# A change to a kernel

A Trainium2 kernel in raw Bass. Each change is traced through the code before it is run; then its result is given, and at the end why.

## The inputs

The reference program's inputs, by name, type and shape:

~~~text
r_dense_features: float32 [2048, 128]
ids: int32 [2048, 26]
tbl_0: float32 [1250, 128]
tbl_1: float32 [12500, 128]
tbl_2: float32 [1250, 128]
tbl_3: float32 [1250, 128]
tbl_4: float32 [125000, 128]
tbl_5: float32 [1250, 128]
tbl_6: float32 [1000, 128]
tbl_7: float32 [1000, 128]
tbl_8: float32 [1250, 128]
tbl_9: float32 [1000, 128]
tbl_10: float32 [12500, 128]
tbl_11: float32 [12500, 128]
tbl_12: float32 [1000, 128]
tbl_13: float32 [1250, 128]
tbl_14: float32 [1000, 128]
tbl_15: float32 [1000, 128]
tbl_16: float32 [1250, 128]
tbl_17: float32 [1000, 128]
tbl_18: float32 [1000, 128]
tbl_19: float32 [1250, 128]
tbl_20: float32 [1000, 128]
tbl_21: float32 [1000, 128]
tbl_22: float32 [12500, 128]
tbl_23: float32 [1250, 128]
tbl_24: float32 [12500, 128]
tbl_25: float32 [12500, 128]
W_top1: float32 [479, 512]
b_top1: float32 [512]
W_top2: float32 [512, 256]
b_top2: float32 [256]
W_top3: float32 [256, 1]
~~~

## The kernel

This version passes the check below.

~~~python
import concourse.bass as bass
from concourse import mybir
from contextlib import ExitStack
BATCH = 2048
DIM = 128
TABLE_ROWS = [1250, 12500, 1250, 1250, 125000, 1250, 1000, 1000, 1250, 1000, 12500, 12500, 1000,
              1250, 1000, 1000, 1250, 1000, 1000, 1250, 1000, 1000, 12500, 1250, 12500, 12500]
N_TABLES = len(TABLE_ROWS)
FEATURES = N_TABLES + 1
HIDDEN1 = 512
HIDDEN2 = 256
TILE = 128
N_TILES = BATCH // TILE
SLOTS = 2
GROUPS = N_TILES // SLOTS
GCOLS = SLOTS * TILE
N_ONEHOT = 7
SMALL = min(TABLE_ROWS)
ONEHOT_TABLES = [f for f in range(N_TABLES) if TABLE_ROWS[f] == SMALL][:N_ONEHOT]
GATHERED_TABLES = [f for f in range(N_TABLES) if f not in ONEHOT_TABLES]
N_GATHERED = len(GATHERED_TABLES)
TABLE_ORDER = GATHERED_TABLES + ONEHOT_TABLES
SPLIT = N_GATHERED + 1
OH_ROWS = 8
OH_PARTS = SMALL // OH_ROWS
OH_PER_BANK = 512 // GCOLS
OH_BANKS = -(-N_ONEHOT // OH_PER_BANK)
PER_BANK = 512 // TILE
T_BATCHES = -(-SPLIT // PER_BANK)
T_USES = OH_BANKS + SLOTS * T_BATCHES
assert T_USES % 2 == 0
ROWS = 32
PACK = 128 // ROWS
GMM = TILE // PACK
CHUNK = 8
CHUNKS = GMM // CHUNK
PAIR_G = FEATURES - 1
PAIRS = FEATURES * (FEATURES - 1) // 2
PAIR_KT = -(-PAIRS // 128)
KT1 = PAIR_KT + 1
M1 = HIDDEN1 // 128
M2 = HIDDEN2 // 128
UNIT = OH_ROWS * DIM
W1_UNITS = KT1 * HIDDEN1 // UNIT
UNITS = N_ONEHOT + W1_UNITS + M1 * HIDDEN2 // UNIT
STAGES = PAIR_G * GCOLS // UNIT
def pair_moves():
    moves, row = [], 0
    for f in range(FEATURES - 1):
        g = f
        while g < PAIR_G:
            n = min(PAIR_G - g, 128 - row % 128)
            moves.append((f, g, n, row // 128, row % 128))
            g += n
            row += n
    return moves
MOVES = pair_moves()
def w1_rows():
    place = [0] + [f + 1 for f in TABLE_ORDER]
    start = [f * (2 * FEATURES - f - 1) // 2 for f in range(FEATURES)]
    rows = []
    for i in range(FEATURES):
        for j in range(i + 1, FEATURES):
            f, g = sorted((place[i], place[j]))
            rows.append(start[f] + g - f - 1)
    unused = [0] * (PAIR_KT * 128 - PAIRS)
    return rows + unused + list(range(PAIRS, PAIRS + DIM))
def copies_before(n, bank):
    return (n + 1 - bank) // 2
def build(nc, dense, dense_t, ids, tables, w1, b1, w2, b2, w3, out):
    fp32 = mybir.dt.float32
    fp32r = mybir.dt.float32r
    i32 = mybir.dt.int32
    ALU = mybir.AluOpType
    ACT = mybir.ActivationFunctionType
    dense_v = dense.rearrange("(p t) d -> p t d", t=N_TILES)
    ids_v = ids.rearrange("(p t) f -> p (t f)", t=N_TILES)
    out_v = out.rearrange("(p t) o -> p (t o)", t=N_TILES)
    ctx = ExitStack()
    with ctx:
        def sb(name, shape, dt=fp32):
            return ctx.enter_context(nc.sbuf_tensor(name, shape, dt))
        def pb(name, shape):
            return ctx.enter_context(nc.psum_tensor(name, shape, fp32))
        def sem(name):
            return ctx.enter_context(nc.semaphore(name))
        ids_all = sb("ids_all", [128, N_TILES * N_TABLES], i32)
        ids_tile = sb("ids_tile", [128, SLOTS, N_GATHERED], i32)
        ids_cast = sb("ids_cast", [128, SLOTS, N_ONEHOT], fp32r)
        emb = sb("emb", [128, SLOTS, N_GATHERED, DIM])
        dns = sb("dns", [128, SLOTS, DIM])
        featT = sb("featT", [128, SLOTS, TILE, ROWS])
        gram_all = sb("gram", [128, PAIR_G * GCOLS])
        gram = gram_all[0:PAIR_G, :].rearrange("f (g n) -> f g n", g=PAIR_G)
        stage = gram_all[:, 0:STAGES * UNIT].rearrange("p (i n) -> p i n", i=STAGES)
        table_high = sb("table_high", [OH_PARTS, N_ONEHOT, OH_ROWS * DIM], fp32r)
        table_low = sb("table_low", [OH_PARTS, N_ONEHOT, OH_ROWS * DIM], fp32r)
        row_id_int = sb("row_id_int", [128, OH_ROWS], i32)
        row_id = sb("row_id", [128, OH_ROWS])
        onehot = sb("onehot", [128, 2, OH_ROWS, GCOLS], fp32r)
        x1 = sb("x1", [128, KT1, GCOLS])
        x1_high = sb("x1_high", [128, KT1, GCOLS], fp32r)
        x1_low = sb("x1_low", [128, KT1, GCOLS], fp32r)
        h1 = sb("h1", [128, 2, GCOLS])
        h1_high = sb("h1_high", [128, M1, GCOLS], fp32r)
        h1_low = sb("h1_low", [128, M1, GCOLS], fp32r)
        h2 = sb("h2", [128, M2, GCOLS])
        y = sb("y", [128, N_TILES])
        w1_high = sb("w1_high", [128, KT1, HIDDEN1], fp32r)
        w1_low = sb("w1_low", [128, KT1, HIDDEN1], fp32r)
        w2_high = sb("w2_high", [128, M1, HIDDEN2], fp32r)
        w2_low = sb("w2_low", [128, M1, HIDDEN2], fp32r)
        w3_sb = sb("w3_sb", [128, M2])
        b1_sb = sb("b1_sb", [128, M1])
        b2_sb = sb("b2_sb", [128, M2])
        ident = sb("ident", [128, 128])
        ident_r = sb("ident_r", [128, 128], fp32r)
        ps_t = [pb(f"ps_t{i}", [128, PER_BANK * TILE]) for i in range(2)]
        ps_g = [pb(f"ps_g{i}", [128, CHUNK, 128]) for i in range(2)]
        ps_m = [pb(f"ps_m{i}", [128, 512]) for i in range(2)]
        ids_loaded = sem("ids_loaded")
        ids_copied = sem("ids_copied")
        pool_passed = sem("pool_passed")
        sp_passed = sem("sp_passed")
        gathered = [sem(f"gathered{b}") for b in range(SLOTS)]
        dense_loaded = [sem(f"dense_loaded{b}") for b in range(SLOTS)]
        biases_loaded = sem("biases_loaded")
        ident_ready = sem("ident_ready")
        pads_zeroed = sem("pads_zeroed")
        row_ids_made = sem("row_ids_made")
        setup_done = sem("setup_done")
        unit_loaded = [sem(f"unit_loaded{i}") for i in range(UNITS)]
        unit_high = sem("unit_high")
        unit_low = sem("unit_low")
        ids_casted = sem("ids_casted")
        ids_spread = sem("ids_spread")
        onehot_made = sem("onehot_made")
        onehot_used = sem("onehot_used")
        transposed = sem("transposed")
        bank_copied = [sem(f"bank_copied{i}") for i in range(2)]
        gram_made = sem("gram_made")
        gram_copied = sem("gram_copied")
        pairs_packed = sem("pairs_packed")
        dense_packed = sem("dense_packed")
        x1_high_made = sem("x1_high_made")
        x1_low_made = sem("x1_low_made")
        h1_made = sem("h1_made")
        h1_copied = sem("h1_copied")
        h1_low_made = sem("h1_low_made")
        h2_made = sem("h2_made")
        h2_copied = sem("h2_copied")
        y_made = sem("y_made")
        y_copied = sem("y_copied")
        out_stored = sem("out_stored")
        def features(f, n):
            return featT[:, :, :, f:f + n].rearrange("d b s f -> d f b s")
        def transposed_batch(b, i):
            n = OH_BANKS + b * T_BATCHES + i
            k = min(PER_BANK, SPLIT - i * PER_BANK)
            src = ps_t[n % 2][:, 0:k * TILE].rearrange("d (f s) -> d f s", f=k)
            return n, src, features(i * PER_BANK, k)[:, :, b, :]
        x1_tiles = [(128, 0, PAIR_KT - 1), (PAIRS - (PAIR_KT - 1) * 128, PAIR_KT - 1, PAIR_KT), (128, PAIR_KT, KT1)]
        w1_half = KT1 // W1_UNITS
        def unit(u):
            if u < N_ONEHOT:
                src = tables[ONEHOT_TABLES[u]].rearrange("(p k) d -> p k d", k=OH_ROWS)
                return src, table_high[:, u, :], table_low[:, u, :]
            if u < N_ONEHOT + W1_UNITS:
                k = (u - N_ONEHOT) * w1_half
                src = w1.rearrange("(k p) n -> p k n", p=128)[:, k:k + w1_half, :]
                return src, w1_high[:, k:k + w1_half, :], w1_low[:, k:k + w1_half, :]
            return w2.rearrange("(k p) n -> p k n", p=128), w2_high[:, :, :], w2_low[:, :, :]
        def staged(u, like):
            room = stage[0:like.shape[0], u % STAGES, :]
            return room if len(like.shape) == 2 else room.rearrange("p (k n) -> p k n", k=like.shape[1])
        block = ctx.enter_context(nc.Block())
        @block.sync
        def _(sp):
            def load_dense(t, b):
                sp.dma_start(dns[:, b, :], dense_v[:, bass.ds(t, 1), :]).then_inc(dense_loaded[b], 16)
            def pack_x1(q, first=False):
                if not first:
                    sp.wait_ge(x1_high_made, q)
                    sp.sem_inc(sp_passed)
                    sp.wait_ge(x1_low_made, q)
                    sp.sem_inc(sp_passed)
                sp.dma_start(x1[:, PAIR_KT, :], dense_t[:, bass.ds(q * GCOLS, GCOLS)]).then_inc(dense_packed, 16)
                sp.wait_ge(gram_copied, SLOTS * CHUNKS * (q + 1))
                sp.sem_inc(sp_passed)
                for f, g, n, kt, row in MOVES:
                    sp.dma_start(x1[row:row + n, kt, :], gram[f:f + 1, g:g + n, :]).then_inc(pairs_packed, 16)
            def next_dense(q):
                for b in range(SLOTS):
                    sp.wait_ge(transposed, T_BATCHES * (SLOTS * q + b + 1))
                    sp.sem_inc(sp_passed)
                    load_dense(SLOTS * (q + 1) + b, b)
            def load_unit(u):
                src, high, _ = unit(u)
                sp.dma_start(staged(u, src), src).then_inc(unit_loaded[u], 16)
            sp.dma_start(ids_all[:, :], ids_v).then_inc(ids_loaded, 16)
            for b in range(SLOTS):
                load_dense(b, b)
            for u in range(UNITS):
                if u >= STAGES:
                    sp.wait_ge(unit_high, u - STAGES + 1)
                    sp.wait_ge(unit_low, u - STAGES + 1)
                load_unit(u)
            next_dense(0)
            sp.wait_ge(setup_done, 4)
            pack_x1(0, first=True)
            with sp.Fori(1, GROUPS - 1) as q:
                next_dense(q)
                pack_x1(q)
            pack_x1(GROUPS - 1)
            sp.wait_ge(y_copied, GROUPS)
            sp.dma_start(out_v, y[:, :]).then_inc(out_stored, 16)
            sp.wait_ge(out_stored, 16)
        @block.gpsimd
        def _(pool):
            pool.memset(ident[:, :], 0.0).then_inc(ident_ready, 1)
            pool.wait_ge(ident_ready, 1)
            pool.affine_select(out=ident[:, :], in_=ident[:, :], compare_op=ALU.not_equal, fill=1.0,
                               base=0, pattern=[[-1, 128]], channel_multiplier=1).then_inc(ident_ready, 1)
            pool.iota(row_id_int[:, :], pattern=[[1, OH_ROWS]], base=0, channel_multiplier=OH_ROWS).then_inc(row_ids_made, 1)
            def gather(q, b, first=False):
                t = SLOTS * q + b
                if not first:
                    pool.wait_ge(transposed, T_BATCHES * (t - SLOTS + 1))
                    pool.sem_inc(pool_passed)
                pool.tensor_copy(ids_tile[:, b, :], ids_all[:, bass.ds(t * N_TABLES, N_GATHERED)]).then_inc(ids_copied, 1)
                pool.wait_ge(ids_copied, t + 1)
                pool.sem_inc(pool_passed)
                for f in range(N_GATHERED):
                    pool.indirect_dma_start(
                        out=emb[:, b, f, :], out_offset=None, in_=tables[GATHERED_TABLES[f]][:, :],
                        in_offset=bass.IndirectOffsetOnAxis(ap=ids_tile[:, b, f:f + 1], axis=0),
                    ).then_inc(gathered[b], 16)
            pool.wait_ge(ids_loaded, 16)
            for b in range(SLOTS):
                gather(0, b, first=True)
            with pool.Fori(1, GROUPS) as q:
                for b in range(SLOTS):
                    gather(q, b)
        @block.tensor
        def _(pe):
            def spread_ids(i):
                for b in range(SLOTS):
                    last = nc.tensor.matmul(ps_m[i % 2][:, b * TILE:(b + 1) * TILE],
                                            ids_cast[:, b, i:i + 1].to_broadcast([128, 128]), ident_r[:, :],
                                            start=True, stop=True)
                last.then_inc(ids_spread, 1)
            def spread_first_ids(q):
                pe.wait_ge(ids_casted, q + 1)
                for i in range(2):
                    spread_ids(i)
            def bank_free(q, n):
                pe.wait_ge(bank_copied[n % 2], T_USES // 2 * q + n // 2)
            def onehot_products(q, first=False):
                for i in range(N_ONEHOT):
                    j, k = i // OH_PER_BANK, i % OH_PER_BANK
                    pe.wait_ge(onehot_made, N_ONEHOT * q + i + 1)
                    if first:
                        pe.wait_ge(unit_high, i + 1)
                        pe.wait_ge(unit_low, i + 1)
                    if k == 0 and not (first and j < 2):
                        bank_free(q, j)
                    for r in range(OH_ROWS):
                        for part in (table_high, table_low):
                            last = nc.tensor.matmul(
                                ps_t[j % 2][:, k * GCOLS:(k + 1) * GCOLS], part[:, i, r * DIM:(r + 1) * DIM],
                                onehot[0:OH_PARTS, i % 2, r, :], start=(r == 0 and part is table_high),
                                stop=(r == OH_ROWS - 1 and part is table_low))
                    last.then_inc(onehot_used, 1)
                    if i + 2 < N_ONEHOT:
                        spread_ids(i + 2)
            def transposes(q, b):
                pe.wait_ge(gathered[b], 16 * N_GATHERED * (q + 1))
                pe.wait_ge(dense_loaded[b], 16 * (q + 1))
                for i in range(T_BATCHES):
                    n = OH_BANKS + b * T_BATCHES + i
                    bank_free(q, n)
                    for k in range(min(PER_BANK, SPLIT - i * PER_BANK)):
                        f = i * PER_BANK + k
                        src = dns[:, b, :] if f == 0 else emb[:, b, f - 1, :]
                        last = nc.tensor.transpose(ps_t[n % 2][:, k * TILE:(k + 1) * TILE], src, ident[:, :])
                    last.then_inc(transposed, 1)
            def features_ready(q, b):
                for bank in range(2):
                    n = copies_before(OH_BANKS + T_BATCHES * (b + 1), bank)
                    pe.wait_ge(bank_copied[bank], T_USES // 2 * q + n)
            def gram_chunk(q, b, c, first=False):
                n = b * CHUNKS + c
                if not (first and n < 2):
                    pe.wait_ge(gram_copied, SLOTS * CHUNKS * q + n - 1)
                for k in range(CHUNK):
                    s = (c * CHUNK + k) * PACK
                    last = nc.tensor.matmul(ps_g[n % 2][:, k, 0:PACK * PAIR_G], featT[:, b, s:s + PACK, :],
                                            featT[:, b, s:s + PACK, 1:FEATURES], start=True, stop=True)
                last.then_inc(gram_made, 1)
            def split_products(out, w_high, w_low, x_high, x_low, first, final):
                nc.tensor.matmul(out, w_high, x_high, start=first, stop=False)
                nc.tensor.matmul(out, w_high, x_low, start=False, stop=False)
                return nc.tensor.matmul(out, w_low, x_high, start=False, stop=final)
            def layer1(q):
                pe.wait_ge(x1_high_made, q + 1)
                pe.wait_ge(x1_low_made, q + 1)
                for m in range(M1):
                    if m >= 2:
                        pe.wait_ge(h1_copied, M1 * q + m - 1)
                    for kt in range(KT1):
                        n = min(128, PAIRS - kt * 128) if kt < PAIR_KT else 128
                        cols = slice(m * 128, (m + 1) * 128)
                        last = split_products(ps_m[m % 2][:, 0:GCOLS], w1_high[0:n, kt, cols], w1_low[0:n, kt, cols],
                                              x1_high[0:n, kt, :], x1_low[0:n, kt, :], kt == 0, kt == KT1 - 1)
                    last.then_inc(h1_made, 1)
            def layer2(q):
                pe.wait_ge(h1_copied, M1 * (q + 1))
                pe.wait_ge(h1_low_made, M1 * (q + 1))
                for m in range(M2):
                    for kt in range(M1):
                        cols = slice(m * 128, (m + 1) * 128)
                        last = split_products(ps_m[m % 2][:, 0:GCOLS], w2_high[:, kt, cols], w2_low[:, kt, cols],
                                              h1_high[:, kt, :], h1_low[:, kt, :], kt == 0, kt == M1 - 1)
                    last.then_inc(h2_made, 1)
            def layer3(q):
                pe.wait_ge(h2_copied, M2 * (q + 1))
                for b in range(SLOTS):
                    for kt in range(M2):
                        last = nc.tensor.matmul(ps_t[0][:, b:b + 1], h2[:, kt, b * TILE:(b + 1) * TILE],
                                                w3_sb[:, kt:kt + 1], start=(kt == 0), stop=(kt == M2 - 1))
                last.then_inc(y_made, 1)
            pe.wait_ge(ident_ready, 2)
            pe.wait_ge(setup_done, 3)
            spread_first_ids(0)
            onehot_products(0, first=True)
            transposes(0, 0)
            features_ready(0, 0)
            for c in range(CHUNKS):
                gram_chunk(0, 0, c, first=True)
            transposes(0, 1)
            features_ready(0, 1)
            gram_chunk(0, 1, 0)
            spread_first_ids(1)
            for c in range(1, CHUNKS):
                gram_chunk(0, 1, c)
            pe.wait_ge(unit_high, UNITS)
            pe.wait_ge(unit_low, UNITS)
            with pe.Fori(1, GROUPS - 1) as q:
                onehot_products(q)
                transposes(q, 0)
                features_ready(q, 0)
                for c in range(CHUNKS):
                    gram_chunk(q, 0, c)
                layer1(q - 1)
                transposes(q, 1)
                layer2(q - 1)
                features_ready(q, 1)
                gram_chunk(q, 1, 0)
                layer3(q - 1)
                spread_first_ids(q + 1)
                for c in range(1, CHUNKS):
                    gram_chunk(q, 1, c)
                pe.wait_ge(y_copied, q)
            q = GROUPS - 1
            onehot_products(q)
            transposes(q, 0)
            features_ready(q, 0)
            for c in range(CHUNKS):
                gram_chunk(q, 0, c)
            layer1(q - 1)
            transposes(q, 1)
            layer2(q - 1)
            features_ready(q, 1)
            gram_chunk(q, 1, 0)
            layer3(q - 1)
            for c in range(1, CHUNKS):
                gram_chunk(q, 1, c)
            layer1(q)
            layer2(q)
            pe.wait_ge(y_copied, q)
            layer3(q)
        @block.vector
        def _(dve):
            def cast_ids(q):
                src = ids_all[:, bass.ds(q * SLOTS * N_TABLES, SLOTS * N_TABLES)].rearrange("p (b f) -> p b f", b=SLOTS)
                nc.vector.tensor_copy(ids_cast[:, :, :], src[:, :, N_GATHERED:N_TABLES]).then_inc(ids_casted, 1)
            def make_onehot(q, i):
                dve.wait_ge(ids_spread, N_ONEHOT * q + i + 1)
                if i >= 2:
                    dve.wait_ge(onehot_used, N_ONEHOT * q + i - 1)
                elif not (isinstance(q, int) and q == 0):
                    dve.wait_ge(onehot_used, N_ONEHOT * (q - 1) + (N_ONEHOT - 1 - i) // 2 * 2 + i + 1)
                nc.vector.tensor_tensor(
                    onehot[:, i % 2, :, :], ps_m[i % 2][:, 0:GCOLS].unsqueeze(1).to_broadcast([128, OH_ROWS, GCOLS]),
                    row_id[:, :].unsqueeze(2).to_broadcast([128, OH_ROWS, GCOLS]), ALU.is_equal).then_inc(onehot_made, 1)
            def copy_transposes(q, b, i):
                n, src, dst = transposed_batch(b, i)
                if n % 2 == 0:
                    dve.wait_ge(transposed, SLOTS * T_BATCHES * q + b * T_BATCHES + i + 1)
                    nc.vector.tensor_copy(dst, src).then_inc(bank_copied[0], 1)
            def split_x1(q):
                dve.wait_ge(x1_high_made, q + 1)
                for p, k0, k1 in x1_tiles:
                    last = nc.vector.tensor_sub(x1_low[0:p, k0:k1, :], x1[0:p, k0:k1, :],
                                                x1_high[0:p, k0:k1, :].bitcast(fp32))
                last.then_inc(x1_low_made, 1)
            def split_h1(q, m):
                dve.wait_ge(h1_copied, M1 * q + m + 1)
                nc.vector.tensor_sub(h1_low[:, m, :], h1[:, m % 2, :],
                                     h1_high[:, m, :].bitcast(fp32)).then_inc(h1_low_made, 1)
            def group(q, mlp=True, following=True):
                for i in range(2, N_ONEHOT):
                    make_onehot(q, i)
                if following:
                    cast_ids(q + 1)
                for i in range(T_BATCHES):
                    copy_transposes(q, 0, i)
                if mlp:
                    split_x1(q - 1)
                    for m in range(M1 - 1):
                        split_h1(q - 1, m)
                for i in range(T_BATCHES):
                    copy_transposes(q, 1, i)
                    if i == 1 and mlp:
                        split_h1(q - 1, M1 - 1)
                if following:
                    for i in range(2):
                        make_onehot(q + 1, i)
            nc.vector.memset(featT[:, :, :, FEATURES:ROWS], 0.0).then_inc(setup_done, 1)
            dve.wait_ge(row_ids_made, 1)
            nc.vector.tensor_copy(row_id[:, :], row_id_int[:, :]).then_inc(setup_done, 1)
            dve.wait_ge(ident_ready, 2)
            nc.vector.tensor_copy(ident_r[:, :], ident[:, :]).then_inc(setup_done, 1)
            nc.vector.memset(x1[:, PAIR_KT - 1, :], 0.0).then_inc(setup_done, 1)
            dve.wait_ge(ids_loaded, 16)
            dve.wait_ge(setup_done, 4)
            cast_ids(0)
            for i in range(2):
                make_onehot(0, i)
            for u in range(UNITS):
                dve.wait_ge(unit_high, u + 1)
                _, high, low = unit(u)
                nc.vector.tensor_sub(low, staged(u, low), high.bitcast(fp32)).then_inc(unit_low, 1)
            group(0, mlp=False)
            with dve.Fori(1, GROUPS - 1) as q:
                group(q)
            group(GROUPS - 1, following=False)
            split_x1(GROUPS - 1)
            for m in range(M1):
                split_h1(GROUPS - 1, m)
        @block.scalar
        def _(act):
            with nc.allow_non_contiguous_dma(reason="768 bias values, once"):
                act.dma_start(b1_sb[:, :], b1.rearrange("(m p) -> p m", p=128)).then_inc(biases_loaded, 16)
                act.dma_start(b2_sb[:, :], b2.rearrange("(m p) -> p m", p=128)).then_inc(biases_loaded, 16)
                act.dma_start(w3_sb[:, :], w3.rearrange("(m p) o -> p (m o)", p=128)).then_inc(biases_loaded, 16)
            for u in range(UNITS):
                act.wait_ge(unit_loaded[u], 16)
                _, high, _ = unit(u)
                nc.scalar.activation(high, staged(u, high), ACT.Copy).then_inc(unit_high, 1)
            def copy_products(q):
                for j in range(OH_BANKS):
                    k = min(OH_PER_BANK, N_ONEHOT - OH_PER_BANK * j)
                    act.wait_ge(onehot_used, N_ONEHOT * q + OH_PER_BANK * j + k)
                    nc.scalar.activation(
                        features(SPLIT + OH_PER_BANK * j, k),
                        ps_t[j % 2][:, 0:k * GCOLS].rearrange("d (f b s) -> d f b s", f=k, b=SLOTS),
                        ACT.Copy).then_inc(bank_copied[j % 2], 1)
            def copy_transposes(q, b):
                for i in range(T_BATCHES):
                    n, src, dst = transposed_batch(b, i)
                    if n % 2 == 1:
                        act.wait_ge(transposed, SLOTS * T_BATCHES * q + b * T_BATCHES + i + 1)
                        nc.scalar.activation(dst, src, ACT.Copy).then_inc(bank_copied[1], 1)
            def copy_gram(q, b, c):
                n = b * CHUNKS + c
                act.wait_ge(gram_made, SLOTS * CHUNKS * q + n + 1)
                cols = gram[:, :, b * TILE + c * CHUNK * PACK:b * TILE + (c + 1) * CHUNK * PACK]
                cols = cols.rearrange("f g (k s) -> f s k g", s=PACK)
                for s in range(PACK):
                    last = nc.scalar.activation(
                        cols[:, s, :, :], ps_g[n % 2][s * ROWS:s * ROWS + PAIR_G, :, s * PAIR_G:(s + 1) * PAIR_G],
                        ACT.Copy)
                last.then_inc(gram_copied, 1)
            def split_x1(q):
                act.wait_ge(dense_packed, 16 * (q + 1))
                act.wait_ge(pairs_packed, 16 * len(MOVES) * (q + 1))
                for p, k0, k1 in x1_tiles:
                    last = nc.scalar.activation(x1_high[0:p, k0:k1, :], x1[0:p, k0:k1, :], ACT.Copy)
                last.then_inc(x1_high_made, 1)
            def relu1(q, first=False):
                for m in range(M1):
                    act.wait_ge(h1_made, M1 * q + m + 1)
                    if not (first and m < 2):
                        act.wait_ge(h1_low_made, M1 * q + m - 1)
                    nc.scalar.activation(h1[:, m % 2, :], ps_m[m % 2][:, 0:GCOLS], ACT.Relu, bias=b1_sb[:, m:m + 1])
                    nc.scalar.activation(h1_high[:, m, :], ps_m[m % 2][:, 0:GCOLS], ACT.Relu,
                                         bias=b1_sb[:, m:m + 1]).then_inc(h1_copied, 1)
            def relu2(q):
                for m in range(M2):
                    act.wait_ge(h2_made, M2 * q + m + 1)
                    nc.scalar.activation(h2[:, m, :], ps_m[m % 2][:, 0:GCOLS], ACT.Relu,
                                         bias=b2_sb[:, m:m + 1]).then_inc(h2_copied, 1)
            def copy_scores(q):
                act.wait_ge(y_made, q + 1)
                nc.scalar.activation(y[:, bass.ds(q * SLOTS, SLOTS)], ps_t[0][:, 0:SLOTS], ACT.Copy).then_inc(y_copied, 1)
            def group(q, mlp=True, first_mlp=False):
                copy_products(q)
                copy_transposes(q, 0)
                for c in range(CHUNKS):
                    if mlp and c == 0:
                        split_x1(q - 1)
                    copy_gram(q, 0, c)
                if mlp:
                    relu1(q - 1, first=first_mlp)
                copy_transposes(q, 1)
                if mlp:
                    relu2(q - 1)
                copy_gram(q, 1, 0)
                if mlp:
                    copy_scores(q - 1)
                for c in range(1, CHUNKS):
                    copy_gram(q, 1, c)
            act.wait_ge(unit_low, UNITS)
            group(0, mlp=False)
            act.wait_ge(biases_loaded, 48)
            group(1, first_mlp=True)
            with act.Fori(2, GROUPS) as q:
                group(q)
            split_x1(GROUPS - 1)
            relu1(GROUPS - 1)
            relu2(GROUPS - 1)
            copy_scores(GROUPS - 1)
def kernel(**inputs):
    import numpy as _np
    import concourse.bacc as _bacc
    from concourse import mybir as _mybir
    from concourse.bass_utils import run_bass_kernel_spmd as _run
    nc = _bacc.Bacc("TRN2", target_bir_lowering=False, num_devices=1)
    by_tile = _np.asarray(inputs["r_dense_features"]).reshape(TILE, N_TILES, DIM).transpose(2, 1, 0)
    inputs["dense_t"] = by_tile.reshape(DIM, BATCH)
    names = ["r_dense_features", "dense_t", "ids"] + [f"tbl_{f}" for f in range(N_TABLES)]
    names += ["W_top1", "b_top1", "W_top2", "b_top2", "W_top3"]
    arrays, args = {}, {}
    for name in names:
        a = inputs[name]
        if name == "ids":
            a = a[:, TABLE_ORDER]
        if name == "W_top1":
            a = a[w1_rows()]
        a = _np.ascontiguousarray(a)
        arrays[f"in_{name}_dram"] = a
        args[name] = nc.dram_tensor(f"in_{name}_dram", a.shape, _mybir.dt.from_np(a.dtype), kind="ExternalInput").ap()
    out = nc.dram_tensor("out_0_dram", (BATCH, 1), _mybir.dt.float32, kind="ExternalOutput").ap()
    build(nc, args["r_dense_features"], args["dense_t"], args["ids"], [args[f"tbl_{f}"] for f in range(N_TABLES)], args["W_top1"],
          args["b_top1"], args["W_top2"], args["b_top2"], args["W_top3"], out)
    r = _run(nc, [arrays], core_ids=[0])
    return r.results[0]["out_0_dram"]
~~~

## The check

Each version is built for the chip and then run in the instruction-level simulator with its race detector on. The run must end, and the outputs must be finite and agree with the reference within bounds. A version can fail by a data race, a semaphore race, a deadlock, NaN or inf, wrong values, a read of memory that it has not written, or a refusal by the build. The simulator fills memory that was never written with NaN and refuses most reads of bytes that still belong to an earlier tile.

## Change 1, to the kernel above

~~~diff
--- before.py
+++ after.py
@@ -14,7 +14,7 @@
 SLOTS = 2
 GROUPS = N_TILES // SLOTS
 GCOLS = SLOTS * TILE
-N_ONEHOT = 7
+N_ONEHOT = 6
 SMALL = min(TABLE_ROWS)
 ONEHOT_TABLES = [f for f in range(N_TABLES) if TABLE_ROWS[f] == SMALL][:N_ONEHOT]
 GATHERED_TABLES = [f for f in range(N_TABLES) if f not in ONEHOT_TABLES]
@@ -27,8 +27,7 @@
 OH_BANKS = -(-N_ONEHOT // OH_PER_BANK)
 PER_BANK = 512 // TILE
 T_BATCHES = -(-SPLIT // PER_BANK)
-T_USES = OH_BANKS + SLOTS * T_BATCHES
-assert T_USES % 2 == 0
+BANK_USES = [OH_BANKS + (T_BATCHES + 1) // 2, T_BATCHES + T_BATCHES // 2]
 ROWS = 32
 PACK = 128 // ROWS
 GMM = TILE // PACK
@@ -65,8 +64,10 @@
             rows.append(start[f] + g - f - 1)
     unused = [0] * (PAIR_KT * 128 - PAIRS)
     return rows + unused + list(range(PAIRS, PAIRS + DIM))
-def copies_before(n, bank):
-    return (n + 1 - bank) // 2
+def batch_use(b, i):
+    if b == 0:
+        return 1, i
+    return (0, OH_BANKS + i // 2) if i % 2 == 0 else (1, T_BATCHES + i // 2)
 def build(nc, dense, dense_t, ids, tables, w1, b1, w2, b2, w3, out):
     fp32 = mybir.dt.float32
     fp32r = mybir.dt.float32r
@@ -155,10 +156,10 @@
         def features(f, n):
             return featT[:, :, :, f:f + n].rearrange("d b s f -> d f b s")
         def transposed_batch(b, i):
-            n = OH_BANKS + b * T_BATCHES + i
+            bank = batch_use(b, i)[0]
             k = min(PER_BANK, SPLIT - i * PER_BANK)
-            src = ps_t[n % 2][:, 0:k * TILE].rearrange("d (f s) -> d f s", f=k)
-            return n, src, features(i * PER_BANK, k)[:, :, b, :]
+            src = ps_t[bank][:, 0:k * TILE].rearrange("d (f s) -> d f s", f=k)
+            return bank, src, features(i * PER_BANK, k)[:, :, b, :]
         x1_tiles = [(128, 0, PAIR_KT - 1), (PAIRS - (PAIR_KT - 1) * 128, PAIR_KT - 1, PAIR_KT), (128, PAIR_KT, KT1)]
         w1_half = KT1 // W1_UNITS
         def unit(u):
@@ -253,41 +254,46 @@
                 pe.wait_ge(ids_casted, q + 1)
                 for i in range(2):
                     spread_ids(i)
-            def bank_free(q, n):
-                pe.wait_ge(bank_copied[n % 2], T_USES // 2 * q + n // 2)
-            def onehot_products(q, first=False):
+            def bank_free(q, bank, use):
+                if not (isinstance(q, int) and BANK_USES[bank] * q + use == 0):
+                    pe.wait_ge(bank_copied[bank], BANK_USES[bank] * q + use)
+            def onehot_product(q, i, first=False):
+                j, k = i // OH_PER_BANK, i % OH_PER_BANK
+                pe.wait_ge(onehot_made, N_ONEHOT * q + i + 1)
+                if first:
+                    pe.wait_ge(unit_high, i + 1)
+                    pe.wait_ge(unit_low, i + 1)
+                if k == 0:
+                    bank_free(q, 0, j)
+                for r in range(OH_ROWS):
+                    for part in (table_high, table_low):
+                        last = nc.tensor.matmul(
+                            ps_t[0][:, k * GCOLS:(k + 1) * GCOLS], part[:, i, r * DIM:(r + 1) * DIM],
+                            onehot[0:OH_PARTS, i % 2, r, :], start=(r == 0 and part is table_high),
+                            stop=(r == OH_ROWS - 1 and part is table_low))
+                last.then_inc(onehot_used, 1)
+                if i + 2 < N_ONEHOT:
+                    spread_ids(i + 2)
+            def transpose_batch(q, b, i):
+                if i == 0:
+                    pe.wait_ge(gathered[b], 16 * N_GATHERED * (q + 1))
+                    pe.wait_ge(dense_loaded[b], 16 * (q + 1))
+                bank, use = batch_use(b, i)
+                bank_free(q, bank, use)
+                for k in range(min(PER_BANK, SPLIT - i * PER_BANK)):
+                    f = i * PER_BANK + k
+                    src = dns[:, b, :] if f == 0 else emb[:, b, f - 1, :]
+                    last = nc.tensor.transpose(ps_t[bank][:, k * TILE:(k + 1) * TILE], src, ident[:, :])
+                last.then_inc(transposed, 1)
+            def products_and_transposes(q, first=False):
                 for i in range(N_ONEHOT):
-                    j, k = i // OH_PER_BANK, i % OH_PER_BANK
-                    pe.wait_ge(onehot_made, N_ONEHOT * q + i + 1)
-                    if first:
-                        pe.wait_ge(unit_high, i + 1)
-                        pe.wait_ge(unit_low, i + 1)
-                    if k == 0 and not (first and j < 2):
-                        bank_free(q, j)
-                    for r in range(OH_ROWS):
-                        for part in (table_high, table_low):
-                            last = nc.tensor.matmul(
-                                ps_t[j % 2][:, k * GCOLS:(k + 1) * GCOLS], part[:, i, r * DIM:(r + 1) * DIM],
-                                onehot[0:OH_PARTS, i % 2, r, :], start=(r == 0 and part is table_high),
-                                stop=(r == OH_ROWS - 1 and part is table_low))
-                    last.then_inc(onehot_used, 1)
-                    if i + 2 < N_ONEHOT:
-                        spread_ids(i + 2)
-            def transposes(q, b):
-                pe.wait_ge(gathered[b], 16 * N_GATHERED * (q + 1))
-                pe.wait_ge(dense_loaded[b], 16 * (q + 1))
-                for i in range(T_BATCHES):
-                    n = OH_BANKS + b * T_BATCHES + i
-                    bank_free(q, n)
-                    for k in range(min(PER_BANK, SPLIT - i * PER_BANK)):
-                        f = i * PER_BANK + k
-                        src = dns[:, b, :] if f == 0 else emb[:, b, f - 1, :]
-                        last = nc.tensor.transpose(ps_t[n % 2][:, k * TILE:(k + 1) * TILE], src, ident[:, :])
-                    last.then_inc(transposed, 1)
+                    onehot_product(q, i, first)
+                    if N_ONEHOT - 1 - T_BATCHES <= i < N_ONEHOT - 1:
+                        transpose_batch(q, 0, i - (N_ONEHOT - 1 - T_BATCHES))
             def features_ready(q, b):
                 for bank in range(2):
-                    n = copies_before(OH_BANKS + T_BATCHES * (b + 1), bank)
-                    pe.wait_ge(bank_copied[bank], T_USES // 2 * q + n)
+                    uses = BANK_USES[bank] if b == 1 else (OH_BANKS, T_BATCHES)[bank]
+                    pe.wait_ge(bank_copied[bank], BANK_USES[bank] * q + uses)
             def gram_chunk(q, b, c, first=False):
                 n = b * CHUNKS + c
                 if not (first and n < 2):
@@ -301,18 +307,18 @@
                 nc.tensor.matmul(out, w_high, x_high, start=first, stop=False)
                 nc.tensor.matmul(out, w_high, x_low, start=False, stop=False)
                 return nc.tensor.matmul(out, w_low, x_high, start=False, stop=final)
-            def layer1(q):
-                pe.wait_ge(x1_high_made, q + 1)
-                pe.wait_ge(x1_low_made, q + 1)
-                for m in range(M1):
-                    if m >= 2:
-                        pe.wait_ge(h1_copied, M1 * q + m - 1)
-                    for kt in range(KT1):
-                        n = min(128, PAIRS - kt * 128) if kt < PAIR_KT else 128
-                        cols = slice(m * 128, (m + 1) * 128)
-                        last = split_products(ps_m[m % 2][:, 0:GCOLS], w1_high[0:n, kt, cols], w1_low[0:n, kt, cols],
-                                              x1_high[0:n, kt, :], x1_low[0:n, kt, :], kt == 0, kt == KT1 - 1)
-                    last.then_inc(h1_made, 1)
+            def layer1(q, m):
+                if m == 0:
+                    pe.wait_ge(x1_high_made, q + 1)
+                    pe.wait_ge(x1_low_made, q + 1)
+                if m >= 2:
+                    pe.wait_ge(h1_copied, M1 * q + m - 1)
+                for kt in range(KT1):
+                    n = min(128, PAIRS - kt * 128) if kt < PAIR_KT else 128
+                    cols = slice(m * 128, (m + 1) * 128)
+                    last = split_products(ps_m[m % 2][:, 0:GCOLS], w1_high[0:n, kt, cols], w1_low[0:n, kt, cols],
+                                          x1_high[0:n, kt, :], x1_low[0:n, kt, :], kt == 0, kt == KT1 - 1)
+                last.then_inc(h1_made, 1)
             def layer2(q):
                 pe.wait_ge(h1_copied, M1 * (q + 1))
                 pe.wait_ge(h1_low_made, M1 * (q + 1))
@@ -331,54 +337,43 @@
                 last.then_inc(y_made, 1)
             pe.wait_ge(ident_ready, 2)
             pe.wait_ge(setup_done, 3)
+            def group(q, mlp=True, following=True):
+                first = isinstance(q, int) and q == 0
+                products_and_transposes(q, first)
+                features_ready(q, 0)
+                for c in range(CHUNKS):
+                    gram_chunk(q, 0, c, first)
+                if mlp:
+                    for m in range(M1):
+                        layer1(q - 1, m)
+                        if m < M1 - 2:
+                            transpose_batch(q, 1, m)
+                    for i in range(M1 - 2, T_BATCHES):
+                        transpose_batch(q, 1, i)
+                    layer2(q - 1)
+                else:
+                    for i in range(T_BATCHES):
+                        transpose_batch(q, 1, i)
+                features_ready(q, 1)
+                for c in range(CHUNKS):
+                    gram_chunk(q, 1, c)
+                    if c == 0 and mlp:
+                        layer3(q - 1)
+                    if c == 0 and following:
+                        spread_first_ids(q + 1)
+                if mlp:
+                    pe.wait_ge(y_copied, q)
             spread_first_ids(0)
-            onehot_products(0, first=True)
-            transposes(0, 0)
-            features_ready(0, 0)
-            for c in range(CHUNKS):
-                gram_chunk(0, 0, c, first=True)
-            transposes(0, 1)
-            features_ready(0, 1)
-            gram_chunk(0, 1, 0)
-            spread_first_ids(1)
-            for c in range(1, CHUNKS):
-                gram_chunk(0, 1, c)
+            group(0, mlp=False)
             pe.wait_ge(unit_high, UNITS)
             pe.wait_ge(unit_low, UNITS)
             with pe.Fori(1, GROUPS - 1) as q:
-                onehot_products(q)
-                transposes(q, 0)
-                features_ready(q, 0)
-                for c in range(CHUNKS):
-                    gram_chunk(q, 0, c)
-                layer1(q - 1)
-                transposes(q, 1)
-                layer2(q - 1)
-                features_ready(q, 1)
-                gram_chunk(q, 1, 0)
-                layer3(q - 1)
-                spread_first_ids(q + 1)
-                for c in range(1, CHUNKS):
-                    gram_chunk(q, 1, c)
-                pe.wait_ge(y_copied, q)
-            q = GROUPS - 1
-            onehot_products(q)
-            transposes(q, 0)
-            features_ready(q, 0)
-            for c in range(CHUNKS):
-                gram_chunk(q, 0, c)
-            layer1(q - 1)
-            transposes(q, 1)
-            layer2(q - 1)
-            features_ready(q, 1)
-            gram_chunk(q, 1, 0)
-            layer3(q - 1)
-            for c in range(1, CHUNKS):
-                gram_chunk(q, 1, c)
-            layer1(q)
-            layer2(q)
-            pe.wait_ge(y_copied, q)
-            layer3(q)
+                group(q)
+            group(GROUPS - 1, following=False)
+            for m in range(M1):
+                layer1(GROUPS - 1, m)
+            layer2(GROUPS - 1)
+            layer3(GROUPS - 1)
         @block.vector
         def _(dve):
             def cast_ids(q):
@@ -393,11 +388,10 @@
                 nc.vector.tensor_tensor(
                     onehot[:, i % 2, :, :], ps_m[i % 2][:, 0:GCOLS].unsqueeze(1).to_broadcast([128, OH_ROWS, GCOLS]),
                     row_id[:, :].unsqueeze(2).to_broadcast([128, OH_ROWS, GCOLS]), ALU.is_equal).then_inc(onehot_made, 1)
-            def copy_transposes(q, b, i):
-                n, src, dst = transposed_batch(b, i)
-                if n % 2 == 0:
-                    dve.wait_ge(transposed, SLOTS * T_BATCHES * q + b * T_BATCHES + i + 1)
-                    nc.vector.tensor_copy(dst, src).then_inc(bank_copied[0], 1)
+            def copy_transposes(q, i):
+                bank, src, dst = transposed_batch(1, i)
+                dve.wait_ge(transposed, SLOTS * T_BATCHES * q + T_BATCHES + i + 1)
+                nc.vector.tensor_copy(dst, src).then_inc(bank_copied[bank], 1)
             def split_x1(q):
                 dve.wait_ge(x1_high_made, q + 1)
                 for p, k0, k1 in x1_tiles:
@@ -413,16 +407,16 @@
                     make_onehot(q, i)
                 if following:
                     cast_ids(q + 1)
-                for i in range(T_BATCHES):
-                    copy_transposes(q, 0, i)
                 if mlp:
                     split_x1(q - 1)
-                    for m in range(M1 - 1):
+                    for m in range(M1 - 2):
                         split_h1(q - 1, m)
-                for i in range(T_BATCHES):
-                    copy_transposes(q, 1, i)
-                    if i == 1 and mlp:
-                        split_h1(q - 1, M1 - 1)
+                        copy_transposes(q, m)
+                    split_h1(q - 1, M1 - 2)
+                    copy_transposes(q, M1 - 2)
+                    split_h1(q - 1, M1 - 1)
+                for i in range(M1 - 1 if mlp else 0, T_BATCHES):
+                    copy_transposes(q, i)
                 if following:
                     for i in range(2):
                         make_onehot(q + 1, i)
@@ -458,20 +452,23 @@
                 act.wait_ge(unit_loaded[u], 16)
                 _, high, _ = unit(u)
                 nc.scalar.activation(high, staged(u, high), ACT.Copy).then_inc(unit_high, 1)
-            def copy_products(q):
-                for j in range(OH_BANKS):
-                    k = min(OH_PER_BANK, N_ONEHOT - OH_PER_BANK * j)
-                    act.wait_ge(onehot_used, N_ONEHOT * q + OH_PER_BANK * j + k)
-                    nc.scalar.activation(
-                        features(SPLIT + OH_PER_BANK * j, k),
-                        ps_t[j % 2][:, 0:k * GCOLS].rearrange("d (f b s) -> d f b s", f=k, b=SLOTS),
-                        ACT.Copy).then_inc(bank_copied[j % 2], 1)
-            def copy_transposes(q, b):
-                for i in range(T_BATCHES):
-                    n, src, dst = transposed_batch(b, i)
-                    if n % 2 == 1:
-                        act.wait_ge(transposed, SLOTS * T_BATCHES * q + b * T_BATCHES + i + 1)
-                        nc.scalar.activation(dst, src, ACT.Copy).then_inc(bank_copied[1], 1)
+            def copy_product(q, j):
+                k = min(OH_PER_BANK, N_ONEHOT - OH_PER_BANK * j)
+                act.wait_ge(onehot_used, N_ONEHOT * q + OH_PER_BANK * j + k)
+                nc.scalar.activation(
+                    features(SPLIT + OH_PER_BANK * j, k),
+                    ps_t[0][:, 0:k * GCOLS].rearrange("d (f b s) -> d f b s", f=k, b=SLOTS),
+                    ACT.Copy).then_inc(bank_copied[0], 1)
+            def copy_transposes(q, i):
+                bank, src, dst = transposed_batch(0, i)
+                act.wait_ge(transposed, SLOTS * T_BATCHES * q + i + 1)
+                nc.scalar.activation(dst, src, ACT.Copy).then_inc(bank_copied[bank], 1)
+            def copy_first_half(q):
+                for i in range(N_ONEHOT):
+                    if i % OH_PER_BANK == OH_PER_BANK - 1 or i == N_ONEHOT - 1:
+                        copy_product(q, i // OH_PER_BANK)
+                    if N_ONEHOT - 1 - T_BATCHES <= i < N_ONEHOT - 1:
+                        copy_transposes(q, i - (N_ONEHOT - 1 - T_BATCHES))
             def copy_gram(q, b, c):
                 n = b * CHUNKS + c
                 act.wait_ge(gram_made, SLOTS * CHUNKS * q + n + 1)
@@ -505,16 +502,13 @@
                 act.wait_ge(y_made, q + 1)
                 nc.scalar.activation(y[:, bass.ds(q * SLOTS, SLOTS)], ps_t[0][:, 0:SLOTS], ACT.Copy).then_inc(y_copied, 1)
             def group(q, mlp=True, first_mlp=False):
-                copy_products(q)
-                copy_transposes(q, 0)
+                copy_first_half(q)
                 for c in range(CHUNKS):
                     if mlp and c == 0:
                         split_x1(q - 1)
                     copy_gram(q, 0, c)
                 if mlp:
                     relu1(q - 1, first=first_mlp)
-                copy_transposes(q, 1)
-                if mlp:
                     relu2(q - 1)
                 copy_gram(q, 1, 0)
                 if mlp:
~~~

### Trace

1. Hunks in order.
 - `N_ONEHOT` goes 7 → 6. It sizes the table, id and `emb` buffers, `UNITS`, `T_BATCHES` and every count built on them.
 - `T_USES` and its assert go; `BANK_USES` appears.
 - `copies_before` goes; `batch_use(b, i)` maps a transpose batch to a bank of `ps_t` and a use number.
 - `transposed_batch` takes its bank from `batch_use`.
 - PE: `bank_free` takes a bank and a use. `onehot_product` writes its products only to `ps_t[0]`. `transpose_batch` handles one batch. `products_and_transposes` interleaves them. `features_ready` has new counts.
 - PE: `layer1(q, m)` handles one column block.
 - PE: one `group` replaces the spelled-out bodies; the tail drops one `y_copied` wait.
 - DVE: `copy_transposes(q, i)` copies all of slot 1, interleaved with `split_h1`.
 - ACT: `copy_product` reads bank 0, `copy_transposes(q, i)` copies slot 0, and `copy_first_half` orders both. `group` is shortened.

2. Constants. `SMALL` is 1000, and ten tables have 1000 rows, so six are taken. `N_GATHERED` = 20, `SPLIT` = 21, `OH_PER_BANK` = 2, `OH_BANKS` = 3, `T_BATCHES` = ceil(21/4) = 6. `BANK_USES` = [3 + 7//2, 6 + 3] = [6, 9]. `PAIRS` = 351, `PAIR_KT` = 3, `KT1` = 4, `W1_UNITS` = 2, `UNITS` = 6 + 2 + 1 = 9, `STAGES` = 6. The passing version had `SPLIT` = 20 and 5 batches. Space: `emb` grows by 2·512 = 1024 B per partition, while `table_high` and `table_low` shrink by 4096 B each. The total falls, so space is no concern.

3. Do shapes stay in range? Batch 5 has k = min(4, 21 − 20) = 1, feature 20. Products land at features 21, 23 and 25, two each, ending at 26, below `FEATURES` = 27. `emb[:, b, f - 1, :]` reaches index 19 of 20. The host reorders ids and w1 by `TABLE_ORDER`, which follows the constant. All in range.

4. Does `batch_use` agree with `BANK_USES`? Slot 0 puts batches 0..5 on bank 1 as uses 0..5. Slot 1 puts batches 0, 2, 4 on bank 0 as uses 3, 4, 5 and batches 1, 3, 5 on bank 1 as uses 6, 7, 8. Bank 0 has uses 0..2 for products. Totals of 6 and 9 match, provided every batch is issued.

5. Is every slot 0 batch issued? The PE loop reads `if N_ONEHOT - 1 - T_BATCHES <= i < N_ONEHOT - 1:` then `transpose_batch(q, 0, i - (N_ONEHOT - 1 - T_BATCHES))`. The lower bound is 6 − 1 − 6 = −1. With i from 0 to 5, the condition holds for i = 0, 1, 2, 3, 4, and the batch number is i + 1: 1, 2, 3, 4, 5. Batch 0 would need i = −1, which `range(N_ONEHOT)` never yields. So slot 0 gets five of its six batches, and the missing one is the first.

6. What goes with batch 0? `if i == 0:` guards `pe.wait_ge(gathered[b], ...)` and `pe.wait_ge(dense_loaded[b], ...)`, so for slot 0 neither wait is issued anywhere. Transposes of `emb[:, 0]` would then be unordered with the gathers. Whether they are ever reached depends on the next wait.

7. First PE trip, q = 0. `spread_first_ids(0)` needs `ids_casted` ≥ 1, given by `cast_ids(0)`, and raises `ids_spread` to 2. `onehot_product(0, 0, True)` waits `onehot_made` ≥ 1, `unit_high` ≥ 1 and `unit_low` ≥ 1. DVE makes one-hots 0 and 1 ahead of the unit loop, so all are met. `bank_free(0, 0, 0)` skips because the count is 0. Sixteen matmuls run into `ps_t[0]`, `onehot_used` becomes 1, and `spread_ids(2)` raises `ids_spread` to 3. It rewrites `ps_m[0]` after `onehot_made` ≥ 1 has shown its reader done.

8. Next comes `transpose_batch(0, 0, 1)`. `batch_use(0, 1)` is (1, 1), so `bank_free` evaluates 9·0 + 1 = 1, not skipped: `pe.wait_ge(bank_copied[1], 1)`. No transpose has been issued and `transposed` is 0. Who raises `bank_copied[1]`?
 - ACT, `copy_transposes(q, i)`. ACT passes `act.wait_ge(unit_low, UNITS)` and enters `copy_first_half(0)`. At i = 0, `0 % 2 == 1` is false, so no product copy. The same offset gives `copy_transposes(0, 1)`, which waits `transposed` ≥ 0 + 1 + 1 = 2. It stays at 0.
 - DVE, `copy_transposes(q, i)` of slot 1, first waits `transposed` ≥ 0 + 6 + 0 + 1 = 7, and bank 1 comes only at i = 1 with 8.
 No other line increments `bank_copied[1]`. PE waits for ACT and ACT waits for PE.

9. Can another engine break the cycle? `transposed` is incremented only in `transpose_batch` on PE. DVE completes the units, makes one-hot 2 after `ids_spread` ≥ 3 and `onehot_used` ≥ 1, then stops at one-hot 3 on `ids_spread` ≥ 4. SP finishes the units: the last, u = 8, needs `unit_high` ≥ 3 and `unit_low` ≥ 3, which ACT and DVE supply, needing from PE only its first two spreads. It then stops in `next_dense(0)` on `transposed` ≥ 6. Pool issues both first gathers and stops on `transposed` ≥ 6. All five engines are held.

10. Could a race show before that point? Before stopping, PE reads `ids_cast`, `ident_r`, the tables and one-hot 0, each behind a wait (`ids_casted`, `setup_done` ≥ 3, `unit_high`/`unit_low`, `onehot_made`). On `setup_done` ≥ 3: all four increments come from DVE, and `ids_casted` follows DVE's own wait for 4, so `ident_r` is complete before any spread. DVE rewrites `onehot[:, 0]` for one-hot 2 only after `onehot_used` ≥ 1. ACT touches no PSUM before stopping. The missing `gathered[0]` wait of step 6 stays unexecuted, because no transpose is ever issued.

11. Remaining places, briefly.
 - `layer1(q, m)` keeps `h1_copied` ≥ 4q + m − 1 for m ≥ 2.
 - Slot 1 batches: PE issues 0, 1, then 2..5. DVE copies 0, 1, 2, then 3..5, so all six are covered.
 - The dropped tail wait on `y_copied` is replaced by `if mlp: pe.wait_ge(y_copied, q)` at the end of the last group, before the final `layer3`.
 - `features_ready(q, 0)` expects six copies on bank 1, and only five could ever come.
 None is reached except in the build, and all use legal operands.

12. Weighing. The hang in step 8 is certain on every schedule and met in the first group, after one one-hot product. The missing gather wait would be a data race, but it lies behind the hang. No build rule is seen broken by the operands. The forecast is a deadlock between PE on `bank_copied[1]` ≥ 1 and ACT on `transposed` ≥ 2.

Verdict before the run: it deadlocks (chance of passing: 2 in 100).

### Result

The version deadlocked.

~~~text
DeadlockException: Deadlock detected!
simulate(): machine quiescent with 25 timeline(s) still parked — deadlock:
  core 0 I-1635: parked on SemWait { wait: SyncWait { sync_type: semaphore, id: 125, ant_name: Some("ids_spread"), wait_mode: sem_ge_imm, wait_value: Some(4), wait_reg: None }, receive_overhead_ns: 11 }
  core 0 I-1843: parked on SemWait { wait: SyncWait { sync_type: semaphore, id: 128, ant_name: Some("transposed"), wait_mode: sem_ge_imm, wait_value: Some(2), wait_reg: None }, receive_overhead_ns: 8 }
  core 0 I-371: parked on SemWait { wait: SyncWait { sync_type: semaphore, id: 128, ant_name: Some("transposed"), wait_mode: sem_ge_reg, wait_value: None, wait_reg: Some("Pool_tmp_368") }, receive_overhead_ns: 8 }
[cut]
~~~

## Trying a fix

Step 5 found the fault: slot 0 never gets batch 0. In the message, I-1843 is ACT on `transposed` at 2 (step 8), I-1635 DVE on `ids_spread` at 4; the Pool wait holds its value in a register. The rest is cut.

~~~diff
--- before.py
+++ after.py
@@ -289,6 +289,6 @@
                 for i in range(N_ONEHOT):
                     onehot_product(q, i, first)
-                    if N_ONEHOT - 1 - T_BATCHES <= i < N_ONEHOT - 1:
-                        transpose_batch(q, 0, i - (N_ONEHOT - 1 - T_BATCHES))
+                    if i >= N_ONEHOT - T_BATCHES:
+                        transpose_batch(q, 0, i - (N_ONEHOT - T_BATCHES))
             def features_ready(q, b):
                 for bank in range(2):
@@ -468,6 +468,6 @@
                     if i % OH_PER_BANK == OH_PER_BANK - 1 or i == N_ONEHOT - 1:
                         copy_product(q, i // OH_PER_BANK)
-                    if N_ONEHOT - 1 - T_BATCHES <= i < N_ONEHOT - 1:
-                        copy_transposes(q, i - (N_ONEHOT - 1 - T_BATCHES))
+                    if i >= N_ONEHOT - T_BATCHES:
+                        copy_transposes(q, i - (N_ONEHOT - T_BATCHES))
             def copy_gram(q, b, c):
                 n = b * CHUNKS + c
~~~

With six products and six batches the offset is 0, so PE and ACT both handle batches 0 to 5 in one order. Batch 0 brings back the `gathered` and `dense_loaded` waits, and bank 1 reaches the six copies that `features_ready(q, 0)` expects. The risk is a second fault in the slot 1 interleave, which never ran; its counts of 6 and 9 and its order with `split_h1` come out right when recounted. Chance of passing: 92 in 100.

The patched version passed the check.

The run confirms that slot 0's six batches are all issued and copied, and that the slot 1 interleave, reached for the first time, holds its order; the patched version was not run on a chip. The patch cures the fault. It changes the intended order: batches 1 to 5 each come one product later, so batch 5 now follows the last product instead of coming before it. `N_ONEHOT - T_BATCHES` would again be negative with `N_ONEHOT = 5`, and no assert guards it. Neither hunk was tested alone.

## Why change 1 failed

The rule comes from the code: a `wait_ge` is never met when its count cannot be reached without an increment that lies behind it, on its own engine or behind another engine's wait that depends on it, or that is never issued. Before the change, `transposes` ran `for i in range(T_BATCHES)` on its own after the products, so no offset could drop a batch.

A chip would hang too (not run): the Trainium skill's page on debugging hangs lists unsatisfiable semaphore waits as a cause.

The trace in hindsight. The forecast was right. Steps 5 and 8 decided it and hold: step 5 by evaluating the lower bound and listing the batches issued, step 8 by turning that list into a cycle between PE and ACT. Step 9's account of the other engines agrees with the printed waits of DVE and Pool, except that Pool's value of 6 sits in a register and is not printed.

The second fault, step 6's missing `gathered[0]` and `dense_loaded[0]` waits, is absent from the patched version, since batch 0 is called there and `if i == 0:` holds.

To carry over. When a change hangs one loop's items on the indices of another through an offset, evaluate the offset with the new constants and list every item issued. Where the index starts at 0, a lower bound of -1 drops the first item, and a lower one drops more, along with any wait guarded by `i == 0` and the increments that later waits count on.
